# Message sums: one three-part matmul per block and tile, PSUM layout spread over all eight banks, with the destination look-up moved into the spare columns

A Trainium2 kernel in raw Bass, reviewed for correctness before it was run.

## The reference

~~~python
import numpy as np
import jax
import jax.numpy as jnp
def _softmax(x, axis=-1):
    return jax.nn.softmax(x, axis=axis)
def _gelu(x):
    return jax.nn.gelu(x, approximate=True)
def _silu(x):
    return jax.nn.silu(x)
def _sigmoid(x):
    return jax.nn.sigmoid(x)
def _layernorm(x, axis=-1, eps=1e-05):
    m = jnp.mean(x, axis=axis, keepdims=True)
    v = jnp.var(x, axis=axis, keepdims=True)
    return (x - m) / jnp.sqrt(v + eps)
def _scatter_add(tgt, idx, src, axis=0):
    return tgt.at[idx].add(src)
def _segment_sum(src, seg, n):
    return jax.ops.segment_sum(src, seg, n)
kernel_name = 'mk_rec_standalone_d1_rec_r8_f56a24'
def setup_inputs(seed: int=0):
    np.random.seed(seed)
    _w = jnp.asarray
    def _rec_inputs():
        import jax
        import jax.numpy as jnp
        _rk = jax.random.key(seed)
        r_users = jax.random.randint(jax.random.fold_in(_rk, 1), (1024,), 19, 49991, jnp.int32)
        return r_users
    r_users = _rec_inputs()
    def _L0_rec_setup():
        import jax, jax.numpy as jnp
        import numpy as np
        NUM_USERS = 6250
        NUM_ITEMS = 12500
        N_NODES = NUM_USERS + NUM_ITEMS
        NNZ = 250000
        LATENT = 64
        MINI = 16
        N_LAYERS = 3
        BATCH = 1024
        def _propagate(all_emb, rows, cols, vals):
            acc = all_emb
            x = all_emb
            for _ in range(N_LAYERS):
                x = jax.ops.segment_sum(vals[:, None] * x[cols], rows, num_segments=N_NODES)
                acc = acc + x
            return acc / (N_LAYERS + 1)
        def _upsample_nearest(x):
            idx = jnp.arange(LATENT) * MINI // LATENT
            return x[:, idx]
        key = jax.random.key(seed)
        ks = jax.random.split(key, 10)
        return {'emb_user': 0.1 * jax.random.normal(ks[0], (NUM_USERS, LATENT), jnp.float32), 'emb_item': 0.1 * jax.random.normal(ks[1], (NUM_ITEMS, LATENT), jnp.float32), 'bias_user': jnp.zeros((NUM_USERS, 1), jnp.float32), 'bias_item': jnp.zeros((NUM_ITEMS, 1), jnp.float32), 'mm_emb_user': 0.1 * jax.random.normal(ks[2], (NUM_USERS, MINI), jnp.float32), 'mm_emb_item': 0.1 * jax.random.normal(ks[3], (NUM_ITEMS, MINI), jnp.float32), 'graph_vals': jax.random.uniform(ks[4], (NNZ,), jnp.float32) / 32.0, 'users': jax.random.randint(ks[5], (BATCH,), 0, NUM_USERS, jnp.int32), 'graph_rows': jax.random.randint(ks[6], (NNZ,), 0, N_NODES, jnp.int32), 'graph_cols': jax.random.randint(ks[7], (NNZ,), 0, N_NODES, jnp.int32)}
    _L0_rec_all = _L0_rec_setup()
    _L0_rec_in = {k: v for k, v in _L0_rec_all.items() if k in ('emb_user', 'emb_item', 'bias_user', 'bias_item', 'mm_emb_user', 'mm_emb_item', 'graph_vals', 'graph_rows', 'graph_cols')}
    del _L0_rec_all
    return {'r_users': r_users, 'L0_rec_emb_user': _L0_rec_in['emb_user'], 'L0_rec_emb_item': _L0_rec_in['emb_item'], 'L0_rec_bias_user': _L0_rec_in['bias_user'], 'L0_rec_bias_item': _L0_rec_in['bias_item'], 'L0_rec_mm_emb_user': _L0_rec_in['mm_emb_user'], 'L0_rec_mm_emb_item': _L0_rec_in['mm_emb_item'], 'L0_rec_graph_vals': _L0_rec_in['graph_vals'], 'L0_rec_graph_rows': _L0_rec_in['graph_rows'], 'L0_rec_graph_cols': _L0_rec_in['graph_cols']}
def reference(r_users, L0_rec_emb_user, L0_rec_emb_item, L0_rec_bias_user, L0_rec_bias_item, L0_rec_mm_emb_user, L0_rec_mm_emb_item, L0_rec_graph_vals, L0_rec_graph_rows, L0_rec_graph_cols):
    import jax
    import jax.numpy as jnp
    def _L0_rec_ref(emb_user, emb_item, bias_user, bias_item, mm_emb_user, mm_emb_item, graph_vals, users, graph_rows, graph_cols):
        import jax, jax.numpy as jnp
        import numpy as np
        NUM_USERS = 6250
        NUM_ITEMS = 12500
        N_NODES = NUM_USERS + NUM_ITEMS
        NNZ = 250000
        LATENT = 64
        MINI = 16
        N_LAYERS = 3
        BATCH = 1024
        def _propagate(all_emb, rows, cols, vals):
            acc = all_emb
            x = all_emb
            for _ in range(N_LAYERS):
                x = jax.ops.segment_sum(vals[:, None] * x[cols], rows, num_segments=N_NODES)
                acc = acc + x
            return acc / (N_LAYERS + 1)
        def _upsample_nearest(x):
            idx = jnp.arange(LATENT) * MINI // LATENT
            return x[:, idx]
        all_emb = jnp.concatenate([emb_user, emb_item], axis=0)
        light_out = _propagate(all_emb, graph_rows, graph_cols, graph_vals)
        all_users, all_items = (light_out[:NUM_USERS], light_out[NUM_USERS:])
        mm_all = jnp.concatenate([mm_emb_user, mm_emb_item], axis=0)
        mm_out = _propagate(mm_all, graph_rows, graph_cols, graph_vals)
        mm_users, mm_items = (mm_out[:NUM_USERS], mm_out[NUM_USERS:])
        users_emb = all_users[users] + _upsample_nearest(mm_users[users])
        items_emb = all_items + _upsample_nearest(mm_items)
        rating = users_emb @ items_emb.T
        rating = rating + bias_user[users] + bias_item.T
        return jax.nn.sigmoid(rating)
    y = _L0_rec_ref(L0_rec_emb_user, L0_rec_emb_item, L0_rec_bias_user, L0_rec_bias_item, L0_rec_mm_emb_user, L0_rec_mm_emb_item, L0_rec_graph_vals, r_users, L0_rec_graph_rows, L0_rec_graph_cols)
    return y
_drawn_inputs = setup_inputs
def setup_inputs(seed=0):
    import zlib
    import numpy as np
    out = dict(_drawn_inputs(seed))
    spreads = {'L0_rec_bias_user': (0.0, 0.44), 'L0_rec_bias_item': (0.0, 0.1)}
    factors = {'L0_rec_emb_user': 8.0,
     'L0_rec_emb_item': 8.0,
     'L0_rec_mm_emb_user': 8.0,
     'L0_rec_mm_emb_item': 8.0,
     'L0_rec_graph_vals': 8.0}
    for name, (base, spread) in spreads.items():
        noise = np.random.default_rng([zlib.crc32(name.encode()), seed]).standard_normal(out[name].shape)
        drawn = base * np.exp(spread * noise) if base else spread * noise
        out[name] = jnp.asarray(drawn.astype(out[name].dtype))
    for name, factor in factors.items():
        out[name] = (out[name] * factor).astype(out[name].dtype)
    return out
~~~

## The kernel before

This version passed the check below.

Parts that the change does not touch are left out, as marked.

~~~python
import itertools
from contextlib import ExitStack
import concourse.bass as bass
from concourse import mybir
FP32 = mybir.dt.float32
BF16 = mybir.dt.bfloat16
I32 = mybir.dt.int32
U16 = mybir.dt.uint16
U8 = mybir.dt.uint8
ALU = mybir.AluOpType
ACT = mybir.ActivationFunctionType
AX = mybir.AxisListType
P = 128
USERS, ITEMS, F, MINI = 6250, 12500, 64, 16
NODES = USERS + ITEMS
NNZ = 250000
BATCH = 1024
LAYERS = 3
TILES = -(-NODES // P)
LOG_N = 18
WIDE = (1 << LOG_N) // P
LOG_WIDE = LOG_N - 7
T = 1960
LAST_E = NNZ - (P - 1) * T
EVEN_P = (P - 1) // 16 * 16
FILL_ROW = 255 * P
LIFT = 24
SENTINEL = -float(1 << 100)
SUPERS = -(-TILES // 2)
BLOCK = 4
CHUNK = P * BLOCK
RUNS = TILES + 2
PAD = BLOCK - 1
PER_SUPER = PAD * (RUNS - 1) + CHUNK - 1
REAL = -(-(NNZ + SUPERS * PER_SUPER) // CHUNK)
DUMMIES = REAL * CHUNK - NNZ
EXTRA = DUMMIES - SUPERS * PER_SUPER
NEVER = 1.0e6
HALF = 64
ROWS_M = 3 * HALF
MWIDE = 16 * ROWS_M
CHUNKS_M = 4 * ROWS_M
SKIP = CHUNKS_M - REAL
CH0 = SKIP // 16 * 16
CHUNKS = CHUNKS_M - CH0
BODIES = CHUNKS // 16
DUOS = CHUNKS // 2
P0 = CH0 // 4
B_FIRST = (2 * HALF * 1024 - DUMMIES) // WIDE
B_EDGE = 2 * HALF * 1024 - DUMMIES - B_FIRST * WIDE
B_LEN = (HALF - B_FIRST) * WIDE
assert CH0 % 4 == 0 and BODIES * 16 == CHUNKS and 0 < B_EDGE < WIDE
PIECE_P = [(P0, HALF, HALF + P0), (HALF, 2 * HALF, 0), (2 * HALF, ROWS_M, 2 * HALF)]
UB = 64
MOST_BLOCKS = (NNZ + SUPERS * (PAD * TILES + PAD)) // BLOCK
UNITS = -(-(MOST_BLOCKS + TILES * UB) // UB)
IU = 8
ITERS = -(-UNITS // IU)
ITERS += ITERS % 2
UNITS = ITERS * IU
UCOLS = -(-UNITS // P)
POSTS = UNITS * UB
ROW = BLOCK * F + BLOCK // 2
HROW = ROW // 2
assert POSTS % P == 0 and (POSTS // P) % 4 == 0
HG = 14
PAIRS = HG // 2
HIST = T // HG
assert HIST * HG == T and HIST % 2 == 0
VALUES = TILES + 1
PASSES = [(k, [j for j in range(k - 1, -1, -1) if j >= 9] if k > LOG_WIDE else [],
           [j for j in range(k - 1, -1, -1) if j < 9 or k <= LOG_WIDE]) for k in range(1, LOG_N + 1)]
WITHIN = {7: 0, 8: 1, 2: 2, 3: 3, 4: 4, 5: 5, 6: 6, 0: 7, 1: 8, 9: 9, 10: 10}
UTILES = -(-USERS // P)
U_LANES = USERS - (UTILES - 1) * P
I_FIRST = UTILES * P - USERS
I_TILES = (NODES // P) - UTILES
I_LAST = NODES - (NODES // P) * P
PIECES = [(UTILES, UTILES + 12), (UTILES + 12, TILES), (0, UTILES)]
TOT_DONE = len(PIECES)
SPLIT = 21
SPLITS = TILES // SPLIT
assert SPLITS * SPLIT == TILES
PARTS = 3
XT = PARTS * F
NB = 500
MT = BATCH // P
def build(nc, users, emb_u, emb_i, bias_u, bias_i, mm_u, mm_i, vals, rows, cols, out):
    lanes_d = nc.dram_tensor("lanes_d", [1, CHUNKS_M * CHUNK], BF16)
    dummies_d = nc.dram_tensor("dummies_d", [1, B_LEN], I32)
    runs_d = nc.dram_tensor("runs_d", [1, CHUNKS_M * P], BF16)
    posts = nc.dram_tensor("posts", [POSTS + CHUNKS * P, ROW], FP32)
    bias_parts = nc.dram_tensor("bias_parts", [3, ITEMS], BF16)
    unit_map = nc.dram_tensor("unit_map", [P, UCOLS], I32)
    user_rows = nc.dram_tensor("user_rows", [P * UTILES, F], FP32)
    out_v = out.rearrange("(p m) n -> p m n", m=MT)
    posts_flat = posts.rearrange("r w -> (r w)")
    with ExitStack() as ctx:
        def sb(name, shape, dt):
            return ctx.enter_context(nc.sbuf_tensor(name, shape, dt))
        def sem(name):
            return ctx.enter_context(nc.semaphore(name))
        store = sb("store", [P, (TILES + 1) * XT // 2], FP32)
        new = sb("new", [P, (TILES + IU - 1) * F], FP32)
        total = sb("total", [P, TILES * F], FP32)
        ring = sb("ring", [P, 10400], FP32)
        new3 = new[:, :].rearrange("p (t f) -> p t f", f=F)
        total3 = total[:, :].rearrange("p (t f) -> p t f", f=F)
        xparts = store[:, :].bitcast(BF16).rearrange("p (t x f) -> p t x f", x=PARTS, f=F)
        xflat = store[:, :].bitcast(BF16)
        keys = [store[:, b * MWIDE:(b + 1) * MWIDE] for b in range(2)]
        loads = [store[:, (2 + b) * MWIDE:(3 + b) * MWIDE] for b in range(2)]
# ... lines 113 to 131 left out
        W = RUNS + 1
# ... lines 133 to 150 left out
        dest_m = sb("dest_m", [P, CHUNKS], I32)
        dparts = sb("dparts", [P, SUPERS, 2, PARTS], BF16)
        dflat = dparts[:, :, :, :].rearrange("p s k x -> p (s k x)")
        super_d = sb("super_d", [1, CHUNKS], I32)
# ... lines 155 to 164 left out
        runs_r = ring[:, 8304:8816].bitcast(BF16)
        rhot = ring[:, 8816:9840].bitcast(BF16).rearrange("p (k e) -> p k e", k=2)
        found = ring[:, 9840:9856].rearrange("p (h e) -> p h e", h=2)
        super_f = ring[0:1, 8960:8960 + CHUNKS]
        order_i = ring[:, 8304:8304 + CHUNKS].bitcast(I32)
# ... lines 170 to 186 left out
        who_emb = ring[:, 8608:9120].rearrange("p (m f) -> p m f", f=F)
        items_12 = xflat[:, 0:ITEMS]
        items_33 = xflat[:, ITEMS:2 * ITEMS]
        items_3b = new[:, :].bitcast(BF16)[:, 0:ITEMS]
        rest1 = flat[:, 0:1024].rearrange("p (n c) -> p n c", n=2)
# ... lines 192 to 224 left out
        psum = ctx.enter_context(nc.psum_tensor("psum", [P, 8, 512], FP32))
# ... lines 226 to 358 left out
        MSTEPS_HIGH = [16, 15, 14, 13, 12, 11, 10, 9]
        MSTEPS_LOW = [8, 7, 6, 5, 4, 3, 2, 1, 0]
        TURNS = 2 * (LOG_N - LOG_WIDE)
        SORT_STEPS = sum(len(a) + len(b) for _, a, b in PASSES)
        STRETCHES = [(sum(len(b) for k, a, b in PASSES if not a), True)]
        for k, second_way, first_way in PASSES:
            if second_way:
                STRETCHES += [(len(second_way), True), (len(first_way), k < LOG_N)]
        assert sum(n for n, _ in STRETCHES) == SORT_STEPS
        KEY_SORTED = SORT_STEPS + 4 * TURNS
        KEY_M1 = KEY_SORTED + 6
        KEY_HIGH = KEY_M1 + 2 + len(MSTEPS_HIGH)
        KEY_M2 = KEY_HIGH + 6
        KEY_LOW = KEY_M2 + len(MSTEPS_LOW)
        KEY_M3 = KEY_LOW + 6
        LOAD_HIGH = SORT_STEPS + 2 + len(MSTEPS_HIGH)
        LOAD_LOW = LOAD_HIGH + len(MSTEPS_LOW)
# ... lines 376 to 381 left out
        AT_SORTED = (SORT_STEPS + TURNS) % 2
        AT_M1 = 1 - AT_SORTED
        AT_HIGH = (AT_M1 + 1 + len(MSTEPS_HIGH)) % 2
        AT_M2 = 1 - AT_HIGH
        AT_LOW = (AT_M2 + len(MSTEPS_LOW)) % 2
        AT_M3 = 1 - AT_LOW
        AHEADS = SORT_STEPS + 1 + len(MSTEPS_HIGH) + len(MSTEPS_LOW)
        block = ctx.enter_context(nc.Block())
        @block.sync
        def _(sp):
# ... lines 392 to 439 left out
            for layer in range(LAYERS):
                done = layer * CHUNKS
                sp.wait_ge(s_x3, (layer + 1) * SPLITS)
                with sp.Fori(0, BODIES) as i:
                    for h in range(2):
                        if layer == 0:
                            sp.wait_ge(s_rhot, i * 2 + (h + 1))
                            sp.sem_inc(s_sppace, 1)
                            sp.dma_start(runs_r, runs_d[0:1, bass.ds(i * (16 * P) + (CH0 + h * 8) * P, 8 * P)].broadcast_to([P, 8 * P])).then_inc(s_drow, 16)
                        for b in range(2):
                            sp.wait_ge(s_hots, i * 8 + (layer * DUOS + h * 4 + b * 2 + 2))
                            sp.sem_inc(s_sppace, 1)
                            sp.dma_start(idx[b], lanes_d[0:1, bass.ds(i * (16 * CHUNK) + (CH0 + h * 8 + b * 4) * CHUNK, 4 * CHUNK)].broadcast_to([P, 4 * CHUNK])).then_inc(s_idx[b], 16)
                for h in range(2):
                    sp.wait_ge(s_scat[h], 128 * BODIES * (layer + 1))
                with sp.Fori(0, ITERS // 2) as i:
                    for s in range(2):
                        sp.wait_ge(s_digits, i * 2 + (layer * ITERS + s + 1))
                        sp.sem_inc(s_sppace, 1)
                        sp.dma_start(got[s], posts_flat[bass.ds(i * (2 * IU * UB * ROW) + s * IU * UB * ROW, IU * UB * ROW)].rearrange(
                            "(u p w) -> p u w", u=IU, w=HROW)).then_inc(s_got[s], 16)
            sp.wait_ge(s_tot, TOT_DONE)
# ... lines 462 to 464 left out
            with sp.Fori(0, ITEMS // NB) as j:
                for m in range(MT):
                    sp.wait_ge(s_sig, j * MT + (MT + m + 1))
                    sp.dma_start(out_v[:, m, bass.ds(j * NB, NB)], rated[:, m, :]).then_inc(s_out[m], 16)
            for m in range(MT):
                sp.wait_ge(s_out[m], 16 * (ITEMS // NB))
        @block.scalar
        def _(act):
# ... lines 473 to 610 left out
            def rate(j, first):
                for m in range(MT):
# ... lines 613 to 615 left out
                    nc.scalar.activation(rated[:, m, :], psum[:, m, 0:NB], ACT.Sigmoid,
                                         bias=who_bias[:, m:m + 1]).then_inc(s_sig, 1)
            rate(0, True)
            with act.Fori(1, ITEMS // NB) as j:
                rate(j, False)
        @block.gpsimd
        def _(pool):
# ... lines 623 to 656 left out
            for layer in range(LAYERS):
# ... lines 658 to 661 left out
                with pool.Fori(0, BODIES) as i:
                    for n in range(16):
# ... lines 664 to 666 left out
                        pool.indirect_dma_start(
                            out=posts[:, :], out_offset=bass.IndirectOffsetOnAxis(ap=dring[:, h, c:c + 1], axis=0),
                            in_=msg[:, n, :], in_offset=None).then_inc(s_scat[h], 16)
            pool.wait_ge(s_whoidx, 1)
            for m in range(MT):
                pool.indirect_dma_start(
                    out=who_bias[:, m:m + 1], out_offset=None, in_=bias_u[:, :],
                    in_offset=bass.IndirectOffsetOnAxis(ap=who_i[:, 0, m:m + 1], axis=0)).then_inc(s_whobias, 16)
            pool.wait_ge(s_urows, 16)
            for m in range(MT):
                pool.indirect_dma_start(
                    out=who_emb[:, m, :], out_offset=None, in_=user_rows[:, :],
                    in_offset=bass.IndirectOffsetOnAxis(ap=who_i[:, 3, m:m + 1], axis=0)).then_inc(s_uemb, 16)
        @block.vector
        def _(dve):
# ... lines 682 to 728 left out
            def hot_group(i, s, first):
                if not first:
                    dve.wait_ge(s_hotused, i * 2 + (s - 1))
                of = [b[:, bass.ds(i * (2 * HG) + s * HG, HG)].rearrange("p (g o c) -> p g o c", o=1, c=2) for b in (col_b, row_b)]
                split = SUPERS * HG
                for x, a, n in ((0, 0, SUPERS), (1, split, VALUES)):
# ... lines 735 to 739 left out
            for s in range(2):
                hot_group(0, s, True)
            with dve.Fori(1, HIST // 2) as i:
                for s in range(2):
                    hot_group(i, s, False)
            dve.wait_ge(s_hot, HIST)
            key_i = keys[0].bitcast(I32)
# ... lines 747 to 839 left out
            def flips(k):
# ... lines 841 to 855 left out
                else:
                    nc.vector.tensor_scalar(of, of, back[:, 1:2], None, ALU.mult).then_inc(s_flip, 1)
            def compare(n, keyed, low, high, low_to, high_to, mask, inplace=False):
                if n:
                    dve.wait_ge(s_key, keyed)
# ... lines 861 to 945 left out
            mask = [mmasks[n % 2][:, 0:16 * HALF].rearrange("p (o k s) -> p o k s", o=2, s=HALF)]
            compare(n, KEY_M1 + 1, group(keys[a], 0), group(keys[b], 2), group(keys[b], 0), group(keys[b], 2), mask, True)
            dve.wait_ge(s_mask, n + 1)
            dve.wait_ge(s_load, n)
# ... lines 950 to 973 left out
            nc.vector.tensor_copy(runs_b.rearrange("p (c l) -> p c l", l=P), bits_r).then_inc(s_lanes, 1)
            for b in range(6):
                dve.wait_ge(s_turned, TN_M3 + b + 1)
                nc.vector.tensor_copy(keys[AT_M3][:, b * 512:(b + 1) * 512], psum[:, 6 + b % 2, :]).then_inc(s_key, 1)
            dve.wait_ge(s_key, KEY_M3)
            dve.wait_ge(s_lturn, LT_M3)
            dve.wait_ge(s_lanes, 1)
            key_i, other_i = keys[AT_M3].bitcast(I32), keys[1 - AT_M3].bitcast(I32)
            link(nc.vector.tensor_scalar(bits_m, key_i, P - 1, None, ALU.bitwise_and))
            link(nc.vector.tensor_scalar(other_i, key_i, 23, 255, ALU.logical_shift_right, ALU.bitwise_and))
            flat_v, flat_l = (of[:, :, :].rearrange("p c b -> p (c b)") for of in (vals_m, lanes_m))
            for p, e, s in PIECE_P:
                to = slice((p - P0) * 16, (e - P0) * 16)
                of_rows = "p (s o k) -> p s o k"
                nc.vector.tensor_copy(flat_v[:, to].rearrange(of_rows, o=2, k=8), by_row(loads[AT_M3], p))
                nc.vector.tensor_copy(flat_l[:, to].rearrange(of_rows, o=2, k=8), by_row(bits_m, p))
                to = slice((p - P0) * 4, (e - P0) * 4)
                firsts = slice(0, 8, 4)
                last = nc.vector.tensor_copy(super_f[:, to].rearrange(of_rows, o=2, k=2), by_row(other_i, p)[0:1, :, :, firsts])
            link(last)
            link(nc.vector.tensor_scalar(super_f, super_f, 1.0, 0.0, ALU.subtract, ALU.max))
            link(nc.vector.tensor_scalar(super_f, super_f, float(SUPERS - 1), None, ALU.min))
            link(nc.vector.tensor_scalar(super_d[:, :], super_f, float(2 * PARTS), None, ALU.mult))
            dve.wait_ge(s_orders, 1)
            nc.vector.tensor_scalar(dest_m[:, :], order_i, rank_f[:, 0:1], None, ALU.add)
            nc.vector.memset(xparts[:, TILES, :, :], 0.0).then_inc(s_decoded, 1)
            dve.wait_ge(s_uoff, 16)
            dve.sem_inc(s_hots, 4)
            dve.sem_inc(s_rhot, 1)
            dve.sem_inc(s_found, 2)
            dve.sem_inc(s_sent, 2)
            dve.sem_inc(s_msg, 16)
            dve.sem_inc(s_added, 2)
            dve.sem_inc(s_unit, 2)
            dve.sem_inc(s_add, 2)
            dve.sem_inc(s_digits, 2)
            offs = unit_off[:, :].rearrange("o (i u) -> o i u", u=IU)
            nc.vector.tensor_copy(first_off[:, :].rearrange("o (i u) -> o i u", u=1), offs[:, :, 0:1])
            nc.vector.tensor_tensor(slot_off[:, :].rearrange("o (i u) -> o i u", u=IU), offs,
                                    offs[:, :, 0:1].broadcast_to([1, P * UCOLS // IU, IU]), ALU.subtract).then_inc(s_slots, 1)
            dve.wait_ge(s_slots, 1)
            def keep_rest(layer, q):
                a, b = q * SPLIT, (q + 1) * SPLIT
                dve.wait_ge(s_x1, layer * SPLITS + q + 1)
                if q >= 2:
                    dve.wait_ge(s_x3, layer * SPLITS + q - 1)
                nc.vector.tensor_tensor(rest[q % 2], new3[:, a:b, :], xparts[:, a:b, 0, :], ALU.subtract).then_inc(s_xr, 1)
                if layer == 0:
                    nc.vector.tensor_copy(total3[:, a:b, :], new3[:, a:b, :]).then_inc(s_taken, 1)
                else:
                    nc.vector.tensor_tensor(total3[:, a:b, :], total3[:, a:b, :], new3[:, a:b, :], ALU.add).then_inc(s_taken, 1)
            def third_part(layer, q):
                a, b = q * SPLIT, (q + 1) * SPLIT
                dve.wait_ge(s_x2, layer * SPLITS + q + 1)
                dve.wait_ge(s_xr, layer * SPLITS + q + 1)
                nc.vector.tensor_tensor(xparts[:, a:b, 2, :], rest[q % 2], xparts[:, a:b, 1, :], ALU.subtract).then_inc(s_x3, 1)
            for layer in range(LAYERS):
                done = layer * CHUNKS
                dve.wait_ge(s_lanesd, 128)
                keep_rest(layer, 0)
                for q in range(SPLITS):
                    if q + 1 < SPLITS:
                        keep_rest(layer, q + 1)
                    third_part(layer, q)
                dve.wait_ge(s_x3, (layer + 1) * SPLITS)
                def join(sent, d):
                    dve.wait_ge(s_sent, sent)
                    sums = psum[:, d % 2 * 2:d % 2 * 2 + 2, :].rearrange("p s (a e x f) -> p (s a) e f x", a=2, e=2, x=2)
                    nc.vector.tensor_reduce(msg_sums[:, d, :, :].rearrange("p a (e f) -> p a e f", f=F), sums, AX.X, ALU.add).then_inc(s_added, 1)
                def run_hots(landed, looked):
                    dve.wait_ge(s_drow, landed)
                    if looked is not None:
                        dve.wait_ge(s_looked, looked)
                    for k in range(2):
                        last = nc.vector.tensor_scalar(rhot[:, k, :], runs_r, lane_f[:, k:k + 1], None, ALU.is_equal)
                    last.then_inc(s_rhot, 1)
                def place(i, h):
                    dve.wait_ge(s_looked, i * 2 + (h + 1))
                    nc.vector.tensor_reduce(found[:, h, :], psum[:, 4 + h, 0:8 * PARTS].rearrange("p (c x) -> p c x", x=PARTS),
                                            AX.X, ALU.add).then_inc(s_found, 1)
                    dve.wait_ge(s_found, i * 2 + (h + 3))
                    nc.vector.tensor_tensor(dest_m[:, bass.ds(i * 16 + h * 8, 8)], found[:, h, :], dest_m[:, bass.ds(i * 16 + h * 8, 8)],
                                            ALU.add).then_inc(s_placing, 1)
                def refill(i, h, first):
                    dve.wait_ge(s_msg, i * 16 + (done + h * 8 + 8))
                    if layer == 0:
                        dve.wait_ge(s_placing, i * 2 + (h + 1))
                    if layer or not first:
                        dve.wait_ge(s_scat[h], i * 128 + layer * BODIES * 128)
                    if layer == 0:
                        dve.sem_inc(s_dvepace, 1)
                    at = bass.ds(i * 16 + h * 8, 8)
                    nc.vector.tensor_copy(dring[:, h, :], dest_m[:, at])
                    nc.vector.tensor_copy(msg_lanes[:, h * 8:h * 8 + 8, :, :], lanes_m[:, at, :].rearrange("p s (a e) -> p s a e", e=2))
                    nc.vector.tensor_copy(vring[:, h, :].rearrange("p (s e) -> p s e", e=BLOCK), vals_m[:, at, :]).then_inc(s_ringed, 1)
                def send(i, first, final=False):
                    for h in range(2):
                        for j in range(4):
                            d = h * 4 + j
                            dve.wait_ge(s_sent, i * 8 + (layer * DUOS + d + 1))
                            if j % 2 == 0:
                                dve.wait_ge(s_idx[j // 2], i * 32 + (layer * BODIES * 2 + h + 1) * 16)
                            for k in range(2):
                                last = nc.vector.tensor_scalar(hot[d % 2][:, k, :], idx[j // 2][:, j % 2 * 2 * CHUNK:(j % 2 + 1) * 2 * CHUNK],
                                                               lane_f[:, k:k + 1], None, ALU.is_equal)
                            last.then_inc(s_hots, 1)
                            if not (first and d < 2):
                                join(i * 8 + (layer * DUOS + d + 1), (d + 6) % 8)
                            if j == 1:
                                if layer == 0:
                                    place(i, h)
                                refill(i, h, first)
                            if layer == 0 and j == 2 and not (final and h == 1):
                                run_hots(i * 32 + 16 * (h + 2), i * 2 + (h + 1))
                if layer == 0:
                    run_hots(16, None)
                    send(0, True)
                    with dve.Fori(1, BODIES - 1) as i:
                        send(i, False)
                    send(BODIES - 1, False, True)
                else:
                    send(0, True)
                    with dve.Fori(1, BODIES) as i:
                        send(i, False)
                for d in range(2):
                    join((layer + 1) * DUOS + d + 1, 6 + d)
                dve.wait_ge(s_clean, layer + 1)
                def prepare(i, s):
                    it = layer * ITERS + s
                    dve.wait_ge(s_laned, i * 2 + (it + 1))
                    dve.wait_ge(s_copied, i * 2 + (it + 1))
                    nc.vector.tensor_scalar(power[s].bitcast(U16), high[s].rearrange("p u w -> p (u w)").bitcast(U16), 0xFF80, None,
                                            ALU.bitwise_and).then_inc(s_power, 1)
                    for q in range(2):
                        nc.vector.tensor_tensor(spread[s][:, q, :, :].rearrange("p l (u e) -> p l u e", e=2),
                                                lanes_c[s][:, 4 * q:4 * q + 4, :].rearrange("p (o u) e -> p o u e", o=1).broadcast_to([P, P, 4, 2]),
                                                wide_lane[:, :, :].rearrange("p l (u e) -> p l u e", e=2), ALU.is_equal).then_inc(s_spread, 1)
                    dve.wait_ge(s_power, i * 2 + (it + 1))
                    dve.wait_ge(s_digits, i * 2 + (it + 3))
                    nc.vector.tensor_tensor(lows[s], digits[s], power[s].rearrange("p (o e) -> p o e", o=1).broadcast_to([P, 2, IU * 2 * F]),
                                            ALU.mult).then_inc(s_lows, 1)
                def add(i, s, at_t):
                    it = layer * ITERS + s
                    dve.wait_ge(s_unit, i * 2 + (it + 3))
                    dve.wait_ge(s_add, i * 2 + (it + 2))
                    tiles = new[:, bass.ds(at_t, IU * F)]
                    nc.vector.tensor_tensor(tiles, tiles, psum[:, s % 2, :], ALU.add).then_inc(s_add, 1)
                def tiles_at(first, n):
                    return nc.values_load_multi_w_load_instructions(
                        first_off[0:1, bass.ds(first, n)], engines=(mybir.EngineType.DVE,), min_val=0,
                        max_val=(TILES - 1) * F, skip_runtime_bounds_check_because="the chip clamps each to (TILES - 1) * F above")[1]
                prepare(0, 0)
# ... lines 1126 to 1170 left out
        def _(pe):
            pe.wait_ge(s_ready, 1)
            pe.matmul(joint, ones_f[:, 0:SUPERS], zeros[:, 0:TILES], start=True, stop=True, skip_group_check=True)
            split = SUPERS * HG
            with pe.Fori(0, HIST // 2) as i:
                for s in range(2):
# ... lines 1177 to 1179 left out
                    for c in range(HG):
                        last = pe.matmul(joint, by_super[:, c // 2, :, c % 2], by_tile[:, c // 2, 0:TILES, c % 2],
                                         start=False, stop=True, skip_group_check=True)
                    last.then_inc(s_hotused, 1)
            pe.wait_ge(s_sums, 1)
            pe.matmul(above, earlier[0:SUPERS, :], incl[:, TILES - 1:TILES], start=True, stop=True).then_inc(s_above, 1)
            pe.wait_ge(s_blocks, 1)
            pe.matmul(ahead_p, earlier[0:SUPERS, :], blocks[:, 0:TILES], start=True, stop=True)
            pe.matmul(per_tile, ones_f[0:SUPERS, :], blocks[:, 0:TILES], start=True, stop=True).then_inc(s_perrow, 1)
            pe.wait_ge(s_delta, 1)
            pe.transpose(dturn[0], delta[:, 0:P], ident[0:SUPERS, 0:SUPERS])
# ... lines 1191 to 1211 left out
                    for j in second_way:
                        steps, at = steps + 1, 1 - at
                    carry()
                    turns, at = turns + 1, 1 - at
                for j in first_way:
                    steps, at = steps + 1, 1 - at
            def room(b, key_from, keyed, load_from):
                if b >= 2:
                    if b - 2 < keyed:
                        pe.wait_ge(s_key, key_from + b - 1)
                    else:
                        pe.wait_ge(s_lturn, load_from + b - 2 - keyed + 1)
            def flat_turn(of, b, q):
                n = 4 * b + q
                return of[:, n * P:(n + 1) * P]
            pe.wait_ge(s_key, KEY_SORTED)
            pe.wait_ge(s_bkeys, 1)
            for b in range(10):
                room(b, KEY_SORTED, 6, 4 * TURNS)
                if b == 6:
                    pe.wait_ge(s_load, SORT_STEPS)
                    pe.wait_ge(s_lturn, 4 * TURNS)
                for q in range(4):
                    if b < 4:
                        of = flat_turn(keys[AT_SORTED], b, q)
                    elif b < 6:
                        of = flat_turn(b_keys, b - 4, q)
                    else:
                        of = flat_turn(loads[AT_SORTED], b - 6, q)
                    last = pe.transpose(psum[:, 6 + b % 2, q * P:(q + 1) * P], of, ident[:, :])
                last.then_inc(s_turned, 1)
            pe.wait_ge(s_key, KEY_HIGH)
            for b in range(12):
                room(b, KEY_HIGH, 6, LT_M1)
                if b == 6:
                    pe.wait_ge(s_load, LOAD_HIGH)
                for q in range(4):
                    last = pe.transpose(psum[:, 6 + b % 2, q * P:(q + 1) * P],
                                        flat_turn((keys if b < 6 else loads)[AT_HIGH], b % 6, q), ident[:, :])
                last.then_inc(s_turned, 1)
            pe.wait_ge(s_key, KEY_LOW)
            for b in range(12):
                room(b, KEY_LOW, 6, LT_M2)
                if b == 6:
                    pe.wait_ge(s_load, LOAD_LOW)
                for q in range(4):
                    last = pe.transpose(psum[:, 6 + b % 2, q * P:(q + 1) * P],
                                        flat_turn((keys if b < 6 else loads)[AT_LOW], b % 6, q), ident[:, :])
                last.then_inc(s_turned, 1)
            for layer in range(LAYERS):
                done = layer * CHUNKS
                if layer:
                    pe.wait_ge(s_add, layer * ITERS + 2)
                else:
                    pe.wait_ge(s_lturn, LT_M3)
                    pe.wait_ge(s_decoded, 1)
                def supers(i, n):
                    return nc.values_load_multi_w_load_instructions(
                        super_d[0:1, bass.ds(i * 16 + n, 4)], engines=(mybir.EngineType.PE,), min_val=0,
                        max_val=(SUPERS - 1) * 2 * PARTS, skip_runtime_bounds_check_because="the chip clamps each above")[1]
                def look_up(i, h):
                    pe.wait_ge(s_rhot, i * 2 + (h + 2))
                    pe.wait_ge(s_found, i * 2 + (h + 1))
                    for m in range(8):
                        if m % 4 == 0:
                            at_d = supers(i, h * 8 + m)
                        for k in range(2):
                            last = pe.matmul(psum[:, 4 + h, m * PARTS:(m + 1) * PARTS], rhot[:, k, m * P:(m + 1) * P],
                                             dflat[:, bass.ds(at_d[m % 4] + k * PARTS, PARTS)], start=(k == 0), stop=(k == 1))
                    last.then_inc(s_looked, 1)
                def sums(i, final):
                    for n in range(16):
                        d, c = n // 2, n % 4
                        if c == 0:
                            at_d = supers(i, n)
                        if n % 2 == 0:
                            pe.wait_ge(s_hots, i * 8 + (layer * DUOS + d + 5))
                            pe.wait_ge(s_added, i * 8 + (layer * DUOS + d + 1))
                        for b in range(BLOCK):
                            for k in range(2):
                                of = hot[d % 2][:, k, n % 2 * CHUNK + b * P:n % 2 * CHUNK + (b + 1) * P]
                                pe.matmul(psum[:, c, b * 2 * F:(b + 1) * 2 * F], of, xflat[:, bass.ds(at_d[c] * F + k * XT, 2 * F)],
                                          start=(k == 0), stop=False, skip_group_check=True)
                                last = pe.matmul(psum[:, c, (2 * b + 1) * F:(2 * b + 2) * F], of, xflat[:, bass.ds(at_d[c] * F + (k * XT + 2 * F), F)],
                                                 start=False, stop=(k == 1), skip_group_check=True)
                        if n % 2 == 1:
                            last.then_inc(s_sent, 1)
                        if layer == 0 and n % 8 == 7 and not (final and n == 15):
                            look_up(i + n // 8, 1 - n // 8)
                if layer:
                    with pe.Fori(0, BODIES) as i:
                        sums(i, False)
                else:
                    look_up(0, 0)
                    with pe.Fori(0, BODIES - 1) as i:
                        sums(i, False)
                    sums(BODIES - 1, True)
                pe.wait_ge(s_added, (layer + 1) * DUOS + 2)
                for s in range(2):
                    last = pe.matmul(psum[:, s, :], nothing[:, 0:P], nothing[:, :], start=True, stop=True, skip_group_check=True)
                last.then_inc(s_marked, 1)
                with pe.Fori(0, ITERS // 2) as i:
                    for s in range(2):
                        it = layer * ITERS + s
                        _, at_u = nc.values_load_multi_w_load_instructions(
                            slot_off[0:1, bass.ds(i * (2 * IU) + s * IU, IU)], engines=(mybir.EngineType.PE,), min_val=0,
                            max_val=(IU - 1) * F, skip_runtime_bounds_check_because="each tile has a unit, so that IU units in a row meet at most IU tiles")
                        pe.wait_ge(s_emptied, i * 2 + (it + 1))
                        for u in range(IU):
                            if u % 4 == 0:
                                pe.wait_ge(s_spread, i * 4 + (it * 2 + u // 4 + 1))
                            for e in range(2):
                                pe.matmul(psum[:, s, bass.ds(at_u[u], F)], spread[s][:, u // 4, :, u % 4 * 2 + e],
                                                 high[s][:, u, e * F:(e + 1) * F], start=False, stop=True, skip_group_check=True)
                        pe.wait_ge(s_lows, i * 2 + (it + 1))
                        for u in range(IU):
                            for e in range(2):
                                for k in range(2):
                                    last = pe.matmul(psum[:, s, bass.ds(at_u[u], F)], spread[s][:, u // 4, :, u % 4 * 2 + e],
                                                     lows[s][:, k, (2 * u + e) * F:(2 * u + e + 1) * F], start=False, stop=True, skip_group_check=True)
                        last.then_inc(s_unit, 1)
            for n in range(len(batches)):
                pe.wait_ge(s_stage, n + 1)
                if n >= 2:
                    pe.wait_ge(s_rest1, n - 1)
                for q in range(width(n) // P):
                    last = pe.transpose(psum[:, n % 2, q * P:(q + 1) * P],
                                        istage[:, n % 2, q, :, :].rearrange("p o f -> p (o f)"), ident[:, :])
                last.then_inc(s_it, 1)
            pe.wait_ge(s_ustage, 1)
            for m in range(MT):
                last = pe.transpose(psum[:, 2 + m // 4, m % 4 * P:(m % 4 + 1) * P],
                                    ustage[:, m, :, :].rearrange("p o f -> p (o f)"), ident[:, :])
            last.then_inc(s_ut, 1)
            pe.wait_ge(s_placed, len(batches))
            pe.wait_ge(s_u, 1)
            pe.wait_ge(s_biast, 16)
            with pe.Fori(0, ITEMS // NB) as j:
                cols_j = bass.ds(j * NB, NB)
                for m in range(MT):
                    pe.wait_ge(s_sig, j * MT + (m + 1))
                    of, rows_m = psum[:, m, 0:NB], slice(m * P, (m + 1) * P)
                    pe.matmul(of, u1[:, rows_m], items_12[:, cols_j], start=True, stop=False)
                    pe.matmul(of, u2[:, rows_m], items_12[:, cols_j], start=False, stop=False)
                    pe.matmul(of, u3[:, rows_m], items_12[:, cols_j], start=False, stop=False)
                    pe.matmul(of, u12[:, rows_m], items_33[:, cols_j], start=False, stop=False)
                    pe.matmul(of, u3b[0:F + 3, rows_m], items_3b[0:F + 3, cols_j], start=False, stop=True).then_inc(s_rate, 1)
_INS = ["r_users", "L0_rec_emb_user", "L0_rec_emb_item", "L0_rec_bias_user", "L0_rec_bias_item",
        "L0_rec_mm_emb_user", "L0_rec_mm_emb_item", "L0_rec_graph_vals", "L0_rec_graph_rows",
        "L0_rec_graph_cols"]
def kernel(**inputs):
    import numpy as _np
    import concourse.bacc as _bacc
    from concourse import mybir as _mybir
    from concourse.bass_utils import run_bass_kernel_spmd as _run
    nc = _bacc.Bacc("TRN2", target_bir_lowering=False, num_devices=1)
    arrays, args = {}, []
    for name in _INS:
# ... lines 1370 to 1373 left out
        args.append(nc.dram_tensor(name, a.shape, _mybir.dt.from_np(a.dtype), kind="ExternalInput").ap())
    args.append(nc.dram_tensor("out", (BATCH, ITEMS), _mybir.dt.float32, kind="ExternalOutput").ap())
# ... lines 1376 to 1379 left out
~~~

## The change

The message stage used two matmuls for each block and tile: one of 128 columns for the first two bf16 parts of the embedding, and one of 64 columns that accumulated the third part onto the second. The change issues a single 192-column matmul that covers all three parts, which halves the matmul count. A chunk now takes two banks with two blocks of 192 columns each, so a pair of chunks takes four banks and two pairs alternate over all eight. `join` sums three parts instead of two, and the small destination look-up moves to the unused columns from 384 on of banks 3 and 7.

~~~diff
--- before.py
+++ after.py
@@ -1037,9 +1037,9 @@
                     third_part(layer, q)
                 dve.wait_ge(s_x3, (layer + 1) * SPLITS)
                 def join(sent, d):
                     dve.wait_ge(s_sent, sent)
-                    sums = psum[:, d % 2 * 2:d % 2 * 2 + 2, :].rearrange("p s (a e x f) -> p (s a) e f x", a=2, e=2, x=2)
+                    sums = psum[:, d % 2 * 4:d % 2 * 4 + 4, 0:2 * XT].rearrange("p a (e x f) -> p a e f x", e=2, x=PARTS)
                     nc.vector.tensor_reduce(msg_sums[:, d, :, :].rearrange("p a (e f) -> p a e f", f=F), sums, AX.X, ALU.add).then_inc(s_added, 1)
                 def run_hots(landed, looked):
                     dve.wait_ge(s_drow, landed)
                     if looked is not None:
@@ -1048,9 +1048,9 @@
                         last = nc.vector.tensor_scalar(rhot[:, k, :], runs_r, lane_f[:, k:k + 1], None, ALU.is_equal)
                     last.then_inc(s_rhot, 1)
                 def place(i, h):
                     dve.wait_ge(s_looked, i * 2 + (h + 1))
-                    nc.vector.tensor_reduce(found[:, h, :], psum[:, 4 + h, 0:8 * PARTS].rearrange("p (c x) -> p c x", x=PARTS),
+                    nc.vector.tensor_reduce(found[:, h, :], psum[:, 3 + 4 * h, 2 * XT:2 * XT + 8 * PARTS].rearrange("p (c x) -> p c x", x=PARTS),
                                             AX.X, ALU.add).then_inc(s_found, 1)
                     dve.wait_ge(s_found, i * 2 + (h + 3))
                     nc.vector.tensor_tensor(dest_m[:, bass.ds(i * 16 + h * 8, 8)], found[:, h, :], dest_m[:, bass.ds(i * 16 + h * 8, 8)],
                                             ALU.add).then_inc(s_placing, 1)
@@ -1275,9 +1275,9 @@
                     for m in range(8):
                         if m % 4 == 0:
                             at_d = supers(i, h * 8 + m)
                         for k in range(2):
-                            last = pe.matmul(psum[:, 4 + h, m * PARTS:(m + 1) * PARTS], rhot[:, k, m * P:(m + 1) * P],
+                            last = pe.matmul(psum[:, 3 + 4 * h, 2 * XT + m * PARTS:2 * XT + (m + 1) * PARTS], rhot[:, k, m * P:(m + 1) * P],
                                              dflat[:, bass.ds(at_d[m % 4] + k * PARTS, PARTS)], start=(k == 0), stop=(k == 1))
                     last.then_inc(s_looked, 1)
                 def sums(i, final):
                     for n in range(16):
@@ -1289,12 +1289,11 @@
                             pe.wait_ge(s_added, i * 8 + (layer * DUOS + d + 1))
                         for b in range(BLOCK):
                             for k in range(2):
                                 of = hot[d % 2][:, k, n % 2 * CHUNK + b * P:n % 2 * CHUNK + (b + 1) * P]
-                                pe.matmul(psum[:, c, b * 2 * F:(b + 1) * 2 * F], of, xflat[:, bass.ds(at_d[c] * F + k * XT, 2 * F)],
-                                          start=(k == 0), stop=False, skip_group_check=True)
-                                last = pe.matmul(psum[:, c, (2 * b + 1) * F:(2 * b + 2) * F], of, xflat[:, bass.ds(at_d[c] * F + (k * XT + 2 * F), F)],
-                                                 start=False, stop=(k == 1), skip_group_check=True)
+                                last = pe.matmul(psum[:, n % 4 * 2 + b // 2, b % 2 * XT:(b % 2 + 1) * XT], of,
+                                                 xflat[:, bass.ds(at_d[c] * F + k * XT, XT)], start=(k == 0), stop=(k == 1),
+                                                 skip_group_check=True)
                         if n % 2 == 1:
                             last.then_inc(s_sent, 1)
                         if layer == 0 and n % 8 == 7 and not (final and n == 15):
                             look_up(i + n // 8, 1 - n // 8)
~~~

## The check

The check is the build for the chip, then a run in the instruction-level simulator with its race detector on. The run must end, and the outputs must be finite and agree with the reference within bounds. The ways it can end:

A. it passes
B. a data race: two accesses to the same memory (SBUF, PSUM or DRAM) that nothing orders, a PSUM bank conflict among them
C. a semaphore race: a wait that different increments can meet, or an increment or clear that is not ordered with a wait and can change what the wait sees
D. deadlock or hang: instructions wait on each other for ever, whether the build finds the cycle, the simulator stops, or the run times out
E. NaN or inf turns up in an output or on the way
F. wrong values: finite, but they differ from the reference by more than the check allows
G. a read of memory that was never written or still holds another tile's data, or an access out of bounds
H. the build refuses the kernel: no space, an operand or instruction that the hardware rules do not allow, or a check of the builder such as low-precision accumulation
I. the chip stops the program with an error

## The review, before the run

Sizes: TILES = 147, SUPERS = 74, CHUNKS = 640, BODIES = 40, DUOS = 320, XT = 192.

**Layout of the sums (safe).** Chunk n writes bank `n % 4 * 2 + b // 2`, columns `b % 2 * XT` onward. An even duo fills banks 0–3 and an odd duo banks 4–7. `join` reads `d % 2 * 4` to +4, columns 0:384, as (a, e, f, x). Here a = (n % 2)*2 + b//2 and e = b % 2, the order `msg_sums` had before. All 384 columns are written before the read.

**Operand bounds (safe).** The largest moving offset is 73·6·64 + 192 = 28224. Adding 192 gives 28416 = 148·192, the width of `xflat`. The output of 192 fp32 stays in one bank.

**Written bits (safe).** `start=(k == 0)` clears the bits of the whole bank, but k is the inner loop, so each group closes before the next opens. The look-up's starts clear bits, not data, and no sum is open then.

**Numerics (safe).** The three parts are now added in the fp32 reduce rather than partly in PSUM.

**Shape of the reduce (small doubt).** The input has four free dims that no longer merge (strides 512, 192, 1, 64). The old one had the same rank as written.

**Semaphore counts (safe).** `s_sent`, `s_added`, `s_looked` and `s_found` keep one increment per duo or look-up. Duo D waits for join D−2, which frees its four banks. Look-up L waits for place L−2, which frees its columns.

**Banks 6 and 7 on entry (safe).** PE waits `s_lturn` at LT_M3 and `s_decoded`, and the latter follows `dve.wait_ge(s_key, KEY_M3)`. Layer ends are covered by `pe.wait_ge(s_added, (layer + 1) * DUOS + 2)`.

**Look-up beside sums in one bank (least trusted).** The old look-up had banks 4 and 5 to itself. Now `psum[:, 3 + 4 * h, 2 * XT + m * PARTS:...]` shares bank 3 or 7 with the sums. The bytes are disjoint, but the skill's PSUM page says that two engines in the same bank and quadrant collide even at disjoint columns, and that ordering must be by bank. The semaphores still order only the old separate regions.

- *Trip 0, duo 0 against `place(0, 0)`.* PE runs `look_up(0, 0)`, then duo 0, which needs only `s_hots` ≥ 5 and `s_added` ≥ 1. Chunk 1, blocks 2 and 3, writes bank 3. With `first` true DVE does no join at d = 0 or 1. At d = 1 it waits `s_sent` ≥ 2, which the initial credit already meets, then runs `place(0, 0)` on `s_looked` ≥ 1. That reads bank 3 columns 384:408. Nothing waits for duo 0, so PE writes and DVE reads of bank 3 are unordered.
- *Look-up (i+1, 0) against the join of duo 6.* PE issues it after chunk 15. Its `s_rhot` value comes from DVE step 6, and its `s_found` wait concerns an older place. Duo 7 waited for join 5, not join 6. DVE then does hots 8 and join 6 over banks 0–3 while PE does duo 7 and writes bank 3. These can overlap in real time: join 6 streams 1536 PSUM elements, about 1.6 µs at one per cycle, and duo 7 is 16 matmuls of 192 columns, about 1.3 µs warm.
- *Look-up (i, 1) against the join of duo 3.* `s_sent` fires on chunk 7's last matmul, before the look-up writes bank 7. Join 3 waits on that count alone.
- *Duo 5 against `place(i, 1)`.* Duo 5 needs hots 5 and join 3, both issued before the place that reads bank 7.

No line closes these pairs. A check of byte ranges alone would see no overlap, since columns 384–407 lie past every sum. A race detector that works by PSUM bank reports them in the first body of layer 0.

Chances: A 21%, B 69%, C 1%, D 1%, E 1%, F 2%, G 1%, H 3%, I 1%.

Forecast: B.

## The result

The version failed with a data race.

~~~text
PsumBankConflict: PSUM bank conflict (core 0): PE WRITE(psum) and the earlier DVE READ(psum) both use PSUM bank 3, partitions 0-31, and nothing orders them: the earlier instruction is DVE instruction #1329 and engine PE is only synchronized with DVE instructions through #1326. Two engines may not access one 2048-byte PSUM bank within the same 32-partition quadrant at the same time, reads included and whether or not their bytes overlap (here partitions 0-127 on DVE and 0-127 on PE): the bank is one single-ported RAM per partition and the hardware does not arbitrate. On trn2 the NEFF runs to completion and NRT reports TRAINIUM_NC_ERROR_TYPE_PSUM_COLLISION (NRT_EXEC_COMPLETED_WITH_ERR, code 1004), a colliding read can return corrupted data and a colliding Activation or DVE write is mostly dropped; measured for every pairing of a PE write, an Activation read or write and a DVE read or write in one block, clean across quadrants and across banks. Order the two with a semaphore wait, or put them on different banks. (neuron-cc's scheduler fences such pairs, in a pass concourse does not run; Tile serializes the accesses to each PSUM bank.)
Prior Instruction I-5413 : DVE TensorReduce wait:S[s_looked]>=1 out=[dt.float32@ring_set+9840:[[10400, 128], [1, 8]]] in=[dt.float32@psum_set+1920:[[4096, 128], [3, 8], [1, 3]]] op=AluOpType.add axis=AxisListType.X  update:S[s_found]++1
Current Instruction I-7587 :  PE Matmult out=[dt.float32@psum_set+1536:[[4096, 128], [1, 192]]] in=[dt.bfloat16@store_set:R[PE_tmp_7575][[28416, 128], [1, 192]], dt.bfloat16@ring_set+4864:[[20800, 128], [1, 128]]] start_tensor_calc=True stop_tensor_calc=False tile_size=(128, 128) tile_position=(0, 0) 
~~~

## The repair

A later version passed the same check. Against the failing version:

~~~diff
--- before.py
+++ after.py
@@ -1032,30 +1032,30 @@
                 dve.wait_ge(s_lanesd, 128)
                 keep_rest(layer, 0)
                 for q in range(SPLITS):
                     if q + 1 < SPLITS:
                         keep_rest(layer, q + 1)
                     third_part(layer, q)
                 dve.wait_ge(s_x3, (layer + 1) * SPLITS)
                 def join(sent, d):
                     dve.wait_ge(s_sent, sent)
-                    sums = psum[:, d % 2 * 4:d % 2 * 4 + 4, 0:2 * XT].rearrange("p a (e x f) -> p a e f x", e=2, x=PARTS)
+                    sums = psum[:, d % 2 * 2:d % 2 * 2 + 2, :].rearrange("p s (a e x f) -> p (s a) e f x", a=2, e=2, x=2)
                     nc.vector.tensor_reduce(msg_sums[:, d, :, :].rearrange("p a (e f) -> p a e f", f=F), sums, AX.X, ALU.add).then_inc(s_added, 1)
                 def run_hots(landed, looked):
                     dve.wait_ge(s_drow, landed)
                     if looked is not None:
                         dve.wait_ge(s_looked, looked)
                     for k in range(2):
                         last = nc.vector.tensor_scalar(rhot[:, k, :], runs_r, lane_f[:, k:k + 1], None, ALU.is_equal)
                     last.then_inc(s_rhot, 1)
                 def place(i, h):
                     dve.wait_ge(s_looked, i * 2 + (h + 1))
-                    nc.vector.tensor_reduce(found[:, h, :], psum[:, 3 + 4 * h, 2 * XT:2 * XT + 8 * PARTS].rearrange("p (c x) -> p c x", x=PARTS),
+                    nc.vector.tensor_reduce(found[:, h, :], psum[:, 4 + h, 0:8 * PARTS].rearrange("p (c x) -> p c x", x=PARTS),
                                             AX.X, ALU.add).then_inc(s_found, 1)
                     dve.wait_ge(s_found, i * 2 + (h + 3))
                     nc.vector.tensor_tensor(dest_m[:, bass.ds(i * 16 + h * 8, 8)], found[:, h, :], dest_m[:, bass.ds(i * 16 + h * 8, 8)],
                                             ALU.add).then_inc(s_placing, 1)
                 def refill(i, h, first):
                     dve.wait_ge(s_msg, i * 16 + (done + h * 8 + 8))
                     if layer == 0:
                         dve.wait_ge(s_placing, i * 2 + (h + 1))
                     if layer or not first:
@@ -1065,26 +1065,26 @@
                     at = bass.ds(i * 16 + h * 8, 8)
                     nc.vector.tensor_copy(dring[:, h, :], dest_m[:, at])
                     nc.vector.tensor_copy(msg_lanes[:, h * 8:h * 8 + 8, :, :], lanes_m[:, at, :].rearrange("p s (a e) -> p s a e", e=2))
                     nc.vector.tensor_copy(vring[:, h, :].rearrange("p (s e) -> p s e", e=BLOCK), vals_m[:, at, :]).then_inc(s_ringed, 1)
                 def send(i, first, final=False):
                     for h in range(2):
                         for j in range(4):
                             d = h * 4 + j
                             dve.wait_ge(s_sent, i * 8 + (layer * DUOS + d + 1))
+                            if not (first and d < 2):
+                                join(i * 8 + (layer * DUOS + d + 1), (d + 6) % 8)
                             if j % 2 == 0:
                                 dve.wait_ge(s_idx[j // 2], i * 32 + (layer * BODIES * 2 + h + 1) * 16)
                             for k in range(2):
                                 last = nc.vector.tensor_scalar(hot[d % 2][:, k, :], idx[j // 2][:, j % 2 * 2 * CHUNK:(j % 2 + 1) * 2 * CHUNK],
                                                                lane_f[:, k:k + 1], None, ALU.is_equal)
                             last.then_inc(s_hots, 1)
-                            if not (first and d < 2):
-                                join(i * 8 + (layer * DUOS + d + 1), (d + 6) % 8)
                             if j == 1:
                                 if layer == 0:
                                     place(i, h)
                                 refill(i, h, first)
                             if layer == 0 and j == 2 and not (final and h == 1):
                                 run_hots(i * 32 + 16 * (h + 2), i * 2 + (h + 1))
                 if layer == 0:
                     run_hots(16, None)
                     send(0, True)
@@ -1270,35 +1270,36 @@
                         super_d[0:1, bass.ds(i * 16 + n, 4)], engines=(mybir.EngineType.PE,), min_val=0,
                         max_val=(SUPERS - 1) * 2 * PARTS, skip_runtime_bounds_check_because="the chip clamps each above")[1]
                 def look_up(i, h):
                     pe.wait_ge(s_rhot, i * 2 + (h + 2))
                     pe.wait_ge(s_found, i * 2 + (h + 1))
                     for m in range(8):
                         if m % 4 == 0:
                             at_d = supers(i, h * 8 + m)
                         for k in range(2):
-                            last = pe.matmul(psum[:, 3 + 4 * h, 2 * XT + m * PARTS:2 * XT + (m + 1) * PARTS], rhot[:, k, m * P:(m + 1) * P],
+                            last = pe.matmul(psum[:, 4 + h, m * PARTS:(m + 1) * PARTS], rhot[:, k, m * P:(m + 1) * P],
                                              dflat[:, bass.ds(at_d[m % 4] + k * PARTS, PARTS)], start=(k == 0), stop=(k == 1))
                     last.then_inc(s_looked, 1)
                 def sums(i, final):
                     for n in range(16):
                         d, c = n // 2, n % 4
                         if c == 0:
                             at_d = supers(i, n)
                         if n % 2 == 0:
                             pe.wait_ge(s_hots, i * 8 + (layer * DUOS + d + 5))
                             pe.wait_ge(s_added, i * 8 + (layer * DUOS + d + 1))
                         for b in range(BLOCK):
                             for k in range(2):
                                 of = hot[d % 2][:, k, n % 2 * CHUNK + b * P:n % 2 * CHUNK + (b + 1) * P]
-                                last = pe.matmul(psum[:, n % 4 * 2 + b // 2, b % 2 * XT:(b % 2 + 1) * XT], of,
-                                                 xflat[:, bass.ds(at_d[c] * F + k * XT, XT)], start=(k == 0), stop=(k == 1),
-                                                 skip_group_check=True)
+                                pe.matmul(psum[:, c, b * 2 * F:(b + 1) * 2 * F], of, xflat[:, bass.ds(at_d[c] * F + k * XT, 2 * F)],
+                                          start=(k == 0), stop=False, skip_group_check=True)
+                                last = pe.matmul(psum[:, c, (2 * b + 1) * F:(2 * b + 2) * F], of, xflat[:, bass.ds(at_d[c] * F + (k * XT + 2 * F), F)],
+                                                 start=False, stop=(k == 1), skip_group_check=True)
                         if n % 2 == 1:
                             last.then_inc(s_sent, 1)
                         if layer == 0 and n % 8 == 7 and not (final and n == 15):
                             look_up(i + n // 8, 1 - n // 8)
                 if layer:
                     with pe.Fori(0, BODIES) as i:
                         sums(i, False)
                 else:
                     look_up(0, 0)
~~~

## Which parts matter

Each of these was run through the same check:

- the repair without its part at lines 1041 to 1041 (from `sums = psum[:, d % 2 * 4:d % 2 * 4 + 4, 0:2 * XT].rearrange("p a (e x `) of the failing version: failed with a data race ("PsumBankConflict: PSUM bank conflict (core 0): DVE READ(psum) and the earlier PE WRITE(psum) both use PSUM bank 2, partitions 0-31, and nothing orders them: the earlier instruction is PE instruction #2614 and engine DVE is only synchronized with PE instructions through #2598. Two engines may not access one 2048-byte PSUM bank within the same 32-partition quadrant at the same time, reads included and whether or not their bytes overlap (here partitions 0-127 on PE and 0-127 on DVE): the bank is one single-ported RAM per partition and the hardware does not ")
- the repair without its part at lines 1074 to 1074 (from `if j % 2 == 0:`) of the failing version: deadlocked ("DeadlockException: Deadlock detected! / simulate(): machine quiescent with 13 timeline(s) still parked — deadlock: /   core 0 I-11905: parked on SemWait { wait: SyncWait { sync_type: semaphore, id: 161, ant_name: Some("s_added"), wait_mode: sem_ge_reg, wait_value: None, wait_reg: Some("PE_tmp_7635") }, receive_overhead_ns: 12 }")
- the repair without its part at lines 1080 to 1081 (from `if not (first and d < 2):`) of the failing version: failed with a data race ("RaceCondition: Single-core race (core 0) / WRITE(ring) without proper synchronization with prior op WRITE(ring) which is DVE instruction #1334, but this WRITE is only synchronized with DVE instructions through #1330. / Prior Instruction I-5424 : DVE TensorReduce wait:S[s_sent]>=3 out=[dt.float32@ring_set+4096:[[10400, 128], [129, 4], [1, 128]]] in=[dt.float32@psum_set:[[4096, 128], [128, 8], [1, 64], [64, 2]]] op=AluOpType.add axis=AxisListType.X  update:S[s_added]++1")
- only the part of the repair at lines 1041 to 1041 (from `sums = psum[:, d % 2 * 4:d % 2 * 4 + 4, 0:2 * XT].rearrange("p a (e x `) of the failing version: failed with a data race, as before
- only the part of the repair at lines 1052 to 1052 (from `nc.vector.tensor_reduce(found[:, h, :], psum[:, 3 + 4 * h, 2 * XT:2 * `) of the failing version: failed with a data race, as before
- only the part of the repair at lines 1074 to 1074 (from `if j % 2 == 0:`) of the failing version: failed with a data race, as before

## Why

**The fault.** The change put the look-up's 24 columns into a bank that the sums also write. `look_up` writes, and `place` reads, `psum[:, 3 + 4 * h, 2 * XT + ...]`. The sums write `psum[:, n % 4 * 2 + b // 2, ...]`, which covers all eight banks. The bytes are disjoint, but the bank is shared, and no wait was added between `place` and the sums.

**Reading the message.** The DVE read starts at psum+1920 = 3·512 + 384, which is bank 3 from column 384. Its output ring+9840 is `found` with h = 0, and its wait is `s_looked>=1`, so it is `place(0, 0)` in `send(0, True)`. The PE write starts at psum+1536 = 3·512, bank 3 column 0, with start set. That means n % 4 = 1, b = 2, k = 0.

**Why nothing orders them.** On PE, `look_up(0, 0)` comes first. Duo 0 (chunks 0 and 1) then waits only for `s_hots` ≥ 5 and `s_added` ≥ 1. The credits are 4 and 2, so one real increment is needed: the second compare of DVE step d = 0.

Counting data instructions back from #1329 (`place`), #1328 and #1327 are the compares of d = 1. #1326 is the last compare of d = 0. That is exactly how far the tool says PE is synchronized, so the matmul is chunk 1 of duo 0; duo 2 would have waited for a later compare.

DVE does not wait for duo 0 either. At d = 1 it asks for `s_sent` ≥ 2, which the credit meets. A second run agrees with the count. Its #1334 is the join of d = 2, and #1330 to #1333 are then the `dest_m` add and the three refill copies.

**What the repair does.** It restores the old PSUM layout: the sums in banks 0–3 with two matmuls per block and tile, and the look-up and `place` in `4 + h`. `place` then shares no bank with any sum. This cures the fault, because the accesses no longer meet in one bank; it also gives up the 192-column matmul.

The writer and reader lines belong together. With `join` left on the failing pattern, the run fails on bank 2: the join of an even duo reads banks 0–3 while an odd duo writes banks 2–3. Changing only the line in `join`, or only the line in `place`, still gives a data race.

**What has nothing to do with it.** The repair also moves `join` ahead of the compares. Without that move, the repair as printed is the kernel before the change, which passed, so the move is not needed. Adding the early call alone leaves the race.

The two halves of the move must go together. With both joins present, they write the same `msg_sums` unordered. With neither in `send`, the only joins left on DVE come after every `send` of the layer. PE's duo 2 needs `s_added` ≥ 3, above the credit of 2, while DVE's later step d = 4 needs `s_sent` ≥ 5, which only duo 2 brings. The deadlock message names `s_added` but not the trip.

**Not settled.** The run stopped at the first pair. Other pairs in banks 3 and 7, such as a look-up against a join, are not named in any message printed. Keeping the 192-column layout and adding waits is not run.

## On a chip

Yes, whenever the two accesses overlap in time. The skill's PSUM page says that two engines in one bank and quadrant collide even at disjoint columns: the run ends with status 1004 and a colliding read can return wrong data. By the code, the read fills `found`, which is added into the scatter offsets `dest_m`; no run shown measures whether the overlap happens on silicon.

## The review in hindsight

The forecast was right, and so was the first pair it named. The deciding step was to stop treating disjoint columns as enough: "The bytes are disjoint, but the skill's PSUM page says that two engines in the same bank and quadrant collide even at disjoint columns".

The review then put numbers on trip 0: `s_hots` ≥ 5 and `s_added` ≥ 1 on PE, and `s_sent` ≥ 2 met by credit on DVE. From these it concluded "PE writes and DVE reads of bank 3 are unordered". The tool reports that pair, with `place(0, 0)` as the read and a bank 3 matmul as the write.

The review left 21% for a pass and raised the doubt whether the detector works by bank or by byte; the check's list already counts a PSUM bank conflict as a data race. The other three pairs follow from the waits, but no message printed names them.

## What to carry to other kernels

When a change moves a small result into the spare columns of a PSUM bank that another stream uses, redo the ordering by bank and 32-partition quadrant, not by column. For each bank, list every engine that reads or writes it and find the wait between each two; semaphores designed for separate banks need not order accesses that now share one. Subtract the initial credits first, since a wait that a credit already meets does not wait for any work issued after that credit.
